# A change to a kernel

A Trainium2 kernel in raw Bass. Each change is traced through the code before it is run; then its result is given, and at the end why.

## The inputs

The reference program's inputs, by name, type and shape:

~~~text
x: float32 [32, 64, 512]
ctx_4096: float32 [32, 64, 512]
L0_xattn_Wq: float32 [64, 64]
L0_xattn_bq: float32 [64]
L0_xattn_Wk: float32 [64, 64]
L0_xattn_bk: float32 [64]
L0_xattn_Wv: float32 [64, 64]
L0_xattn_bv: float32 [64]
L0_xattn_Wo: float32 [64, 64]
L0_xattn_bo: float32 [64]
L0_ffn_w_gate: float32 [1376, 512]
L0_ffn_w_up: float32 [1376, 512]
L0_ffn_w_down: float32 [512, 1376]
L0_ffn_s_gate: float32 [1]
L0_ffn_s_up: float32 [1]
L0_ffn_s_down: float32 [1]
L1_xattn_Wq: float32 [512, 64]
L1_xattn_Wk: float32 [512, 64]
L1_xattn_Wv: float32 [512, 64]
L1_xattn_Wo: float32 [64, 512]
L1_xattn_bo: float32 [64]
L1_xattn_g: float32 [1, 64, 1]
L1_ffn_W: float32 [512, 512]
L1_ffn_b: float32 [512]
L1_ffn_A: float32 [512, 32]
L1_ffn_Bmat: float32 [32, 512]
L1_ffn_LiMEs: float32 [8, 32]
~~~

## The kernel

This version passes the check below. Parts that the changes do not touch are left out, as marked.

~~~python
import math
from contextlib import ExitStack
import concourse.bass as bass
from concourse import mybir
from concourse.alu_op_type import AluOpType as ALU
F32, F16, BF16 = mybir.dt.float32, mybir.dt.float16, mybir.dt.bfloat16
ACT = mybir.ActivationFunctionType
X = mybir.AxisListType.X
P = 128
D = 64
L = 512
HEADS = L // D
NC = L // P
BATCHES = 32
TILES = BATCHES * D // P
HALF = (slice(0, D), slice(D, P))
FF = 1376
# ... lines 18 to 21 left out
ROUND = 12582912.0
SQRT7 = math.sqrt(7.0)
LN_SCALE = 24
def chunk(ap, c, n=P):
    return ap[:, c * n:(c + 1) * n]
def exists(i, n):
    return not isinstance(i, int) or 0 <= i < n
def wait(eng, sem, value):
    if not isinstance(value, int) or value > 0:
        eng.wait_ge(sem, value)
def hold(eng, sem, value, passed):
    if not isinstance(value, int) or value > 0:
        eng.wait_ge(sem, value)
        eng.sem_inc(passed, 1)
def sweep(eng, step, n, tail):
    step(0, 0, 0)
    step(1, 1, 0)
    with eng.Fori(1, n // 2 - 1) as j:
        step(2 * j, 0, j)
        step(2 * j + 1, 1, j)
    for i in range(n - 2, n + tail):
        step(i, i % 2, i // 2)
class Shared:
    pass
class Scope:
    def __init__(self, nc, ctx, tag):
        self.nc, self.ctx, self.tag = nc, ctx, tag
    def sb(self, name, shape, dt=F32):
        return self.ctx.enter_context(self.nc.sbuf_tensor(f"{self.tag}_{name}", shape, dt))
    def ps(self, name, shape, dt=F32):
        return self.ctx.enter_context(self.nc.psum_tensor(f"{self.tag}_{name}", shape, dt))
    def sem(self, name):
        return self.ctx.enter_context(self.nc.semaphore(f"{self.tag}_{name}"))
# ... lines 55 to 65 left out
def row_rstd(k, n, start):
# ... lines 67 to 79 left out
    def on_scalar(act):
# ... lines 81 to 83 left out
        act.activation(r.y[:, :], r.ln[:, :], ACT.Exp, scale=-0.5).then_inc(r.y_ok, 1)
    return on_vector, on_scalar
def setup(nc, a, k):
    with ExitStack() as ctx:
# ... lines 88 to 100 left out
        ps = [s.ps(f"ps{i}", [P, 512]) for i in range(8)]
        zero_ok = s.sem("zero_ok")
        ident_ok = s.sem("ident_ok")
        const_ok = s.sem("const_ok")
        x_in = [s.sem(f"x_in{i}") for i in range(4)]
        w_in = s.sem("w_in")
        stat_ok = s.sem("stat_ok")
        mv_ok = s.sem("mv_ok")
        tr = s.sem("tr")
        out0 = s.sem("out0")
        out1 = s.sem("out1")
        row_ok = s.sem("row_ok")
# ... lines 113 to 116 left out
        def _(sp):
            xv = a["x"].rearrange("(t b) d l -> (b d) t l", b=2)
            g = TILES // 4
            for i in range(4):
                sp.dma_start(k.x[:, g * i:g * i + g, :], xv[:, g * i:g * i + g, :]).then_inc(x_in[i], 16)
            sp.wait_ge(zero_ok, 3)
            for n, w in enumerate((a["Wq0"], a["Wk0"], a["Wv0"], a["Wo0"])):
                for h in range(2):
                    sp.dma_start(wbd[HALF[h], n, h * D:(h + 1) * D], w).then_inc(w_in, 16)
                    loads.append(1)
        @block.scalar
        def _(act):
# ... lines 129 to 133 left out
            load(bsmall[0:1, 1, :], a["bk0"].unsqueeze(0))
            load(brow[0:1, 2, :], a["b1"].unsqueeze(0))
            for h in range(2):
                load(k.bv2[HALF[h], :], a["bv0"].unsqueeze(1))
                load(k.bo2[HALF[h], :], a["bo0"].unsqueeze(1))
                load(k.bo1[HALF[h], :], a["bo1"].unsqueeze(1))
                load(k.g8[HALF[h], :], a["g1"].rearrange("a d b -> (a d) b"))
# ... lines 141 to 146 left out
            for q in range(4):
                load(k.A4[:, :, q * RANK:(q + 1) * RANK], a["A1"].rearrange("(c p) r -> p c r", p=P))
                load(bm[q * RANK:(q + 1) * RANK, :], a["Bm1"])
                load(k.limes4[q * RANK:q * RANK + EXPERTS, :, :],
                     a["Li1"].unsqueeze(1).broadcast_to([EXPERTS, 4, RANK]))
            with nc.allow_non_contiguous_dma(reason="256 numbers"):
                load(k.limesT[:, :], a["Li1"].rearrange("e r -> r e"))
            for n, w in enumerate((a["sg"], a["su"], a["sd"])):
                load(k.ffs[:, n:n + 1], w.unsqueeze(0).broadcast_to([P, 1]))
            n_in = 16 * (8 + len(loads))
            for n, w in enumerate((k.wq_hi, k.wk_hi)):
                act.wait_ge(tr, 3 + n)
                act.activation(w[:, :], ps[2 + n][:, :], ACT.Copy).then_inc(out1, 1)
            act_x(act)
            for i in range(NC):
                act.wait_ge(tr, 6 + i)
                act.activation(k.WT[:, i, :], ps[(5, 6, 7, 0)[i]][:, :], ACT.Copy).then_inc(out1, 1)
        n_in = 16 * (8 + 3 + 8 + 4 + 3 + 12 + 1 + 3)
        @block.gpsimd
        def _(pool):
            pool.memset(k.ident[:, :], 0.0).then_inc(zero_ok, 1)
            pool.memset(wbd[:, :, :], 0.0).then_inc(zero_ok, 1)
            pool.memset(k.ind[:, :], 0.0).then_inc(zero_ok, 1)
            pool.wait_ge(zero_ok, 3)
            pool.affine_select(out=k.ident[:, :], in_=k.ident[:, :], compare_op=ALU.not_equal, fill=1.0, base=0,
                               pattern=[[-1, P]], channel_multiplier=1).then_inc(ident_ok, 1)
            iv = k.ind[0:32, :].rearrange("p (h d) -> p h d", h=HEADS)
            pool.affine_select(out=iv, in_=iv, compare_op=ALU.not_equal, fill=1.0, base=0,
                               pattern=[[-1, HEADS], [0, D]], channel_multiplier=1).then_inc(ident_ok, 1)
# ... lines 176 to 191 stand in the diff
                              ALU.add).then_inc(const_ok, 1)
            for t in range(TILES):
                if t % 4 == 0:
                    dve.wait_ge(x_in[t // 4], 16)
                dve.bn_stats(stats[:, t, :], k.x[:, t, :]).then_inc(stat_ok, 1)
            for t in range(TILES):
                dve.wait_ge(stat_ok, t + 1)
                dve.bn_aggr(k.mv[:, t, :], stats[:, t, :]).then_inc(mv_ok, 1)
            vec_x(dve)
            dve.wait_ge(w_in, n_in)
            dve.tensor_scalar(k.g8[:, :], k.g8[:, :], math.sqrt(D), None, ALU.mult).then_inc(row_ok, 1)
            for n in range(2):
                dve.tensor_copy(brow[0:1, n, :].rearrange("p (c d) -> p c d", d=D),
                                bsmall[0:1, n, :].unsqueeze(1).broadcast_to([1, L // D, D])).then_inc(row_ok, 1)
# ... lines 206 to 208 left out
            dve.tensor_tensor(rest[:, :, :], brow[:, :, :], part[:, :, :], ALU.subtract).then_inc(row_ok, 1)
# ... lines 210 to 214 left out
            for n in range(3):
                dve.tensor_copy(k.bias_rows[n][32:33, :], part[0:1, n, :]).then_inc(row_ok, 1)
                dve.tensor_tensor(k.bias_rows[n][64:65, :], rest[0:1, n, :], part[0:1, n, :],
                                  ALU.subtract).then_inc(row_ok, 1)
            dve.tensor_scalar(bm[:, :], bm[:, :], 16.0 / RANK, None, ALU.mult).then_inc(row_ok, 1)
            dve.wait_ge(row_ok, 16)
            dve.tensor_copy(k.bm_parts[:, :], bm[:, :]).then_inc(row_ok, 1)
            dve.wait_ge(row_ok, 17)
            dve.tensor_tensor(k.bm_parts[D:P, :], bm[D:P, :], k.bm_parts[D:P, :], ALU.subtract).then_inc(row_ok, 1)
            dve.wait_ge(tr, 1)
            dve.tensor_copy(k.wT0[:, :, :], ps[0][:, :].rearrange("p (n m) -> p n m", n=4)).then_inc(out0, 1)
            dve.wait_ge(tr, 2)
            dve.tensor_copy(wo1T[:, :, :], ps[1][:, 0:NC * D].rearrange("p (n m) -> p n m", n=NC)).then_inc(out0, 1)
            for n, (hi, lo) in enumerate(((k.wq_hi, k.wq_lo), (k.wk_hi, k.wk_lo))):
                dve.wait_ge(out1, n + 1)
# ... lines 230 to 238 stand in the diff
            pe.wait_ge(w_in, n_in)
            for n in range(4):
                mm = pe.transpose(chunk(ps[0], n), wbd[:, n, :], k.ident[:, :])
            mm.then_inc(tr, 1)
            for c in range(NC):
                mm = pe.transpose(ps[1][:, c * D:(c + 1) * D], chunk(wo1, c), k.ident[0:D, 0:D])
            mm.then_inc(tr, 1)
            for n in range(2):
                for c in range(NC):
                    mm = pe.transpose(chunk(ps[2 + n], c), wdup[:, n, c, :], k.ident[:, :])
                mm.then_inc(tr, 1)
            pe.wait_ge(out0, 2)
            for h in range(HEADS):
                r = HALF[h % 2]
                mm = pe.matmul(ps[(4, 1)[h % 2]][0:D, h * D:(h + 1) * D], wv1[r, h // 2, :], wo1T[r, h // 2, :],
                               start=True, stop=True)
            mm.then_inc(tr, 1)
            for i in range(NC):
                if i == 3:
                    pe.wait_ge(out0, 1)
                for o in range(NC):
                    mm = pe.transpose(chunk(ps[(5, 6, 7, 0)[i]], o), w_nat[:, o, i * P:(i + 1) * P], k.ident[:, :])
                mm.then_inc(tr, 1)
def attention0(nc, a, k):
    with ExitStack() as ctx:
# ... lines 264 to 270 left out
        mx = s.sb("mx", [P, HEADS])
        sh = s.sb("sh", [P, L])
        ex = s.sb("ex", [P, L])
        sm = s.sb("sm", [P, HEADS])
        rs = s.sb("rs", [P, HEADS])
# ... lines 276 to 279 left out
        ag_ok = s.sem("ag_ok")
        psQ, psK, psV, psS, psW, psO = (s.ps("ps" + n, [P, 512]) for n in "QKVSWO")
        (zero_ok, xn_ok, q_ps, k_ps, v_ps, s_ps, w_ps, o_ps, q_ok, k_ok, v_ok, mx_ok, sh_ok, ex_ok, sm_ok, rs_ok, pn_ok,
         wp_ok, x_ok, st_ok, mv_ok, ab_ok) = (s.sem(n) for n in (
             "zero_ok xn_ok q_ps k_ps v_ps s_ps w_ps o_ps q_ok k_ok v_ok mx_ok sh_ok ex_ok sm_ok rs_ok pn_ok "
             "wp_ok x_ok st_ok mv_ok ab_ok").split())
        ctx_in = [s.sem(f"ctx_in{p}") for p in range(2)]
# ... lines 287 to 290 left out
        def _(sp):
            def step(i, p, j):
                wait(sp, v_ps, i - 1)
                sp.dma_start(ctx_n[p][:, :], nat[i]).then_inc(ctx_in[p], 16)
                for r in range(2):
                    for b in range(2):
                        sp.dma_start(ctx_h[p][HALF[r], b], par[i, r, :, b]).then_inc(ctx_in[p], 16)
            sweep(sp, step, TILES, 0)
        @block.gpsimd
        def _(pool):
            for buf in (k_t, v_h[0], v_h[1]):
                pool.memset(buf[:, :, :, :, :], 0.0).then_inc(zero_ok, 1)
            def step(i, p, j):
                pool.wait_ge(rs_ok, i + 1)
                pool.tensor_tensor(pn[:, :].rearrange("p (h e) -> p h e", h=HEADS),
                                   ex[:, :].rearrange("p (h e) -> p h e", h=HEADS),
                                   rs[:, :].unsqueeze(2).broadcast_to([P, HEADS, D]), ALU.mult).then_inc(pn_ok, 1)
            sweep(pool, step, TILES, 0)
        @block.vector
        def _(dve):
# ... lines 311 to 313 left out
            def step(i, p, j):
                t = i - 1
                if exists(t, TILES):
                    dve.wait_ge(s_ps, t + 1)
                    s3 = psS[:, :].rearrange("p (h e) -> p h e", h=HEADS)
                    dve.tensor_reduce(mx[:, :], s3, X, ALU.max).then_inc(mx_ok, 1)
                    dve.wait_ge(mx_ok, t + 1)
                    dve.tensor_tensor(sh[:, :].rearrange("p (h e) -> p h e", h=HEADS), s3,
                                      mx[:, :].unsqueeze(2).broadcast_to([P, HEADS, D]), ALU.subtract).then_inc(sh_ok, 1)
                if exists(i, TILES):
                    dve.wait_ge(k_ps, i + 1)
                    wait(dve, k_ok, 2 * i)
                    dve.wait_ge(zero_ok, 3)
                    for r in range(2):
                        dve.tensor_copy(k_t[HALF[r], :, :, r, :],
                                        psK[HALF[r], :].rearrange("p (c b e) -> p b c e", b=2, e=D)).then_inc(k_ok, 1)
                if exists(t, TILES):
# ... lines 331 to 334 left out
                    dve.reciprocal(rs[:, :], sm[:, :]).then_inc(rs_ok, 1)
# ... lines 336 to 345 left out
        def _(act):
            def step(i, p, j):
                t = i - 1
                if exists(t, TILES):
                    act.wait_ge(sh_ok, t + 1)
                    wait(act, pn_ok, t)
                    act.activation(ex[:, :], sh[:, :], ACT.Exp, scale=D ** -0.5).then_inc(ex_ok, 1)
                if exists(i, TILES):
                    act.wait_ge(q_ps, i + 1)
                    act.activation(q_t[:, :], psQ[:, :], ACT.Copy).then_inc(q_ok, 1)
                    act.wait_ge(v_ps, i + 1)
                    act.wait_ge(zero_ok, 3)
                    for r in range(2):
                        act.activation(v_h[p][HALF[r], :, :, r, :],
                                       psV[HALF[r], :].rearrange("p (b c e) -> p b c e", b=2, e=D), ACT.Identity,
                                       bias=k.bv2[HALF[r], :]).then_inc(v_ok, 1)
                if exists(t, TILES):
                    act.wait_ge(w_ps, t + 1)
                    act.activation(wp[:, :], psW[:, :], ACT.Copy).then_inc(wp_ok, 1)
                    act.wait_ge(mv_ok, t + 1)
                    hold(act, ab_ok, t, k.passed)
                    act.activation(dump[:, :], k.x[:, t, :], ACT.Abs, scale=-1.0, bias=k.mv[:, t, 0:1],
                                   accum_out=k.xabs[:, bass.ds(t, 1)]).then_inc(ab_ok, 1)
            sweep(act, step, TILES, 1)
        @block.tensor
        def _(pe):
            def step(i, p, j):
                t = i - 1
                if exists(i, TILES):
# ... lines 375 to 377 left out
                    for c in range(NC):
                        mm = pe.matmul(chunk(psQ, c), chunk(xn[p], c), k.wT0[:, 0, :], start=False, stop=True,
                                       skip_group_check=True)
# ... lines 381 to 415 left out
def ternary_weights(nc, a, k, raw, raw_in):
    with ExitStack() as ctx:
# ... lines 418 to 426 left out
        psM = s.ps("psM", [P, 512])
        psT = [s.ps(f"psT{i}", [P, 512]) for i in range(6)]
        (abs_ok, pad_ok, sum_ps, mean_ok, den_ok, inv_ok, q1_ok, q2_ok, t_ps, ev_v, ev_a, sc_ok) = (s.sem(n) for n in (
            "abs_ok pad_ok sum_ps mean_ok den_ok inv_ok q1_ok q2_ok t_ps ev_v ev_a sc_ok").split())
# ... lines 431 to 443 left out
        for j in range(FFC):
            rows = min(P, FF - j * P)
# ... lines 446 to 453 left out
        def _(act):
# ... lines 455 to 460 left out
            for g, (n, blocks, rows, dst, width) in enumerate(groups):
                if g % 2:
                    act.wait_ge(t_ps, g + 1)
                    act.activation(dst, psT[g % 6][0:rows, 0:width], ACT.Identity,
                                   bias=k.m_minus[0:rows, :]).then_inc(ev_a, 1)
# ... lines 466 to 515 left out
def feed_forward(nc, a, k):
    with ExitStack() as ctx:
# ... lines 518 to 534 left out
        psG = [s.ps(f"psG{i}", [P, 512]) for i in range(2)]
        psU = [s.ps(f"psU{i}", [P, 512]) for i in range(2)]
        psT = [s.ps(f"psT{i}", [P, 512]) for i in range(2)]
# ... lines 538 to 547 left out
        def _(dve):
# ... lines 549 to 558 left out
            def step(i, p, j):
# ... lines 560 to 571 left out
                if exists(t, TILES):
                    for n in (1, 2):
# ... lines 574 to 579 left out
                        else:
                            q = psT[(NG * (1 - p) + n) % 2]
                            dve.tensor_scalar(hq[:, js[0]:js[0] + 2, :].rearrange("p a b -> p (a b)"), q[:, 0:2 * P],
                                              ROUND, None, ALU.subtract).then_inc(hq_v, 1)
                            last = FF - (FFC - 1) * P
                            dve.tensor_scalar(hq[0:last, FFC - 1, :], q[0:last, 2 * P:3 * P], ROUND, None,
                                              ALU.subtract).then_inc(hq_v, 1)
                if exists(i, TILES):
                    dve.wait_ge(h_ok, NB * i + NB)
                    dve.tensor_reduce(gm[:, :], h[:, :], X, ALU.max, apply_absolute_value=True).then_inc(gm_ok, 1)
# ... lines 590 to 594 left out
                    dve.reciprocal(gi[:, :], gd[:, :]).then_inc(gi_ok, 1)
# ... lines 596 to 610 left out
        def _(act):
            def step(i, p, j):
                t = i - 1
                if exists(i, TILES):
                    for n, (f0, f1) in enumerate(FFB):
                        q = (NB * p + n) % 2
                        hold(act, g_ps, NB * i + n + 1, k.passed)
                        act.activation(r1[q][:, 0:f1 - f0], psG[q][:, 0:f1 - f0], ACT.Relu,
                                       scale=k.sg[:, bass.ds(i, 1)]).then_inc(r1_ok, 1)
                        act.wait_ge(r1_ok, NB * i + n + 1)
                        wait(act, h_ok, NB * i + n - 1)
                        act.activation(r2[q][:, 0:f1 - f0], r1[q][:, 0:f1 - f0], ACT.Square).then_inc(r2_ok, 1)
                if exists(t, TILES):
                    act.wait_ge(t_ps, NG * t + 1)
                    act.activation(hq[:, 0:4, :].rearrange("p a b -> p (a b)"), psT[(NG * (1 - p)) % 2][:, :],
                                   ACT.Identity, bias=k.m_minus[:, :]).then_inc(hq_a, 1)
                if exists(i, TILES):
                    act.wait_ge(qs_ok, i + 1)
                    wait(act, t_ps, NG * i)
                    act.activation(hr[:, :], h[:, :], ACT.Identity, scale=qs[:, :],
                                   bias=k.m_round[:, :]).then_inc(hr_ok, 1)
            sweep(act, step, TILES, 1)
        @block.tensor
        def _(pe):
# ... lines 635 to 640 left out
            def step(i, p, j):
                t = i - 1
                if exists(i, TILES):
                    pe.wait_ge(xq_ok, i + 1)
                    for n, (f0, f1) in enumerate(FFB):
# ... lines 646 to 650 left out
                        mm.then_inc(g_ps, 1)
                        wait(pe, h_ok, NB * i + n - 1)
                        for c in range(NC):
                            mm = pe.matmul(psU[q][:, 0:f1 - f0], chunk(xq[p], c), k.wuT[:, c, f0:f1], start=c == 0,
# ... lines 655 to 658 left out
                if exists(t, TILES):
                    pe.wait_ge(hr_ok, t + 1)
                    for n, js in enumerate(TG):
# ... lines 662 to 667 left out
                        for m in js:
                            w = min(P, FF - m * P)
                            mm = pe.transpose(psT[(NG * (1 - p) + n) % 2][0:w, (m - js[0]) * P:(m - js[0] + 1) * P],
                                              hr[:, m * P:m * P + w], k.ident[:, :])
                        mm.then_inc(t_ps, 1)
# ... lines 673 to 680 left out
            sweep(pe, step, TILES, 1)
def split_shift(dve, m, part, rest, sems, n):
    p_ok, r_ok = sems
    w = m.shape[2]
    dve.tensor_scalar(part[:, :, 0:w], m, -1.0, None, ALU.mult).then_inc(p_ok, 1)
    dve.wait_ge(p_ok, 3 * n + 1)
    dve.scalar_tensor_tensor(out=rest, in0=m, scalar=-1.0, in1=part[:, :, 0:w], op0=ALU.mult,
                             op1=ALU.subtract).then_inc(r_ok, 1)
    dve.wait_ge(r_ok, n + 1)
    dve.tensor_copy(part[:, :, 32:32 + w], rest).then_inc(p_ok, 1)
    dve.wait_ge(p_ok, 3 * n + 2)
    dve.tensor_tensor(part[:, :, 64:64 + w], rest, part[:, :, 32:32 + w], ALU.subtract).then_inc(p_ok, 1)
def key_side(nc, a, k):
    with ExitStack() as ctx:
# ... lines 695 to 841 stand in the diff
        xn = s.sb("xn", [P, L])
        xs = [s.sb(f"xs{h}", [P, L], F16) for h in range(2)]
        mq = s.sb("mq", [P, NC, HEADS])
        mpart = s.sb("mpart", [P, NC, 96], BF16)
        mrest = s.sb("mrest", [P, NC, HEADS])
        mT = s.sb("mT", [96, L], BF16)
        eq = [s.sb(f"eq{i}", [P, L]) for i in range(NC)]
        qn = [s.sb(f"qn{i}", [P, L]) for i in range(NC)]
        lq = s.sb("lq", [P, NC, HEADS])
        rq = s.sb("rq", [P, NC, HEADS])
# ... lines 852 to 859 left out
        ag_ok = s.sem("ag_ok")
        psQ = [s.ps(f"psQ{i}", [P, 512]) for i in range(NC)]
        psR = s.ps("psR", [P, 1024], BF16)
        psX = [s.ps(f"psX{i}", [P, 512]) for i in range(2)]
        psF = s.ps("psF", [P, 512])
        (init_ok, xn_ok, hi_ok, lo_ok, q_ps, mq_ok, part_ok, rest_ok, r_ps, mT_ok, f_ps, eq_ok, lq_ok, rq_ok, qn_ok,
         x_ps, qT_ok, msb_ok, o_ps, y_ok, sq_ok, ss_ps, ln_ok, inv_ok, z_ok, x_ok, st_ok, mv_ok) = (s.sem(n) for n in (
             "init_ok xn_ok hi_ok lo_ok q_ps mq_ok part_ok rest_ok r_ps mT_ok f_ps eq_ok lq_ok rq_ok qn_ok "
             "x_ps qT_ok msb_ok o_ps y_ok sq_ok ss_ps ln_ok inv_ok z_ok x_ok st_ok mv_ok").split())
        vec_x, act_x = row_rstd(k, 2, lambda e: None)
        block = s.block()
        def heads(ap):
            return ap.rearrange("p (h d) -> p h d", h=HEADS)
        @block.vector
        def _(dve):
            def low(b, h):
                dve.wait_ge(hi_ok, b + 1)
                dve.tensor_tensor(xs[h][HALF[1 - h], :], xn[HALF[h], :], xs[h][HALF[h], :],
                                  ALU.subtract).then_inc(lo_ok, 1)
            def queries_max(b):
                for c in range(NC):
                    dve.wait_ge(q_ps, NC * b + c + 1)
                    dve.tensor_reduce(mq[:, c, :], heads(psQ[c][:, :]), X, ALU.max).then_inc(mq_ok, 1)
                dve.wait_ge(mq_ok, NC * b + NC)
                wait(dve, r_ps, b)
                split_shift(dve, mq[:, :, :], mpart, mrest[:, :, :], (part_ok, rest_ok), b)
            def step(b, h, t):
                if h == 0 and exists(t + 1, TILES):
                    normed(t + 1)
                if exists(b, BATCHES):
                    matrix(b, h)
                    for c in range(NC):
                        dve.wait_ge(eq_ok, NC * b + c + 1)
                        dve.tensor_reduce(lq[:, c, :], heads(eq[c][:, :]), X, ALU.add).then_inc(lq_ok, 1)
                    dve.wait_ge(lq_ok, NC * b + NC)
                    wait(dve, qn_ok, NC * b)
                    dve.reciprocal(rq[:, :, :], lq[:, :, :]).then_inc(rq_ok, 1)
                if exists(b + 1, BATCHES):
                    queries_max(b + 1)
                if h == 0 and exists(t + 1, TILES):
                    low(b + 2, 0)
                    low(b + 3, 1)
                u = t - 1
                if h == 1 and exists(u, TILES):
                    result(u)
# ... lines 905 to 913 left out
            def normed(t):
                wait(dve, lo_ok, 2 * t)
                wait(dve, hi_ok, 2 * t)
                dve.tensor_scalar(xn[:, :], k.x[:, t, :], k.mv[:, t, 0:1], k.rstd[:, bass.ds(t, 1)], ALU.subtract,
                                  ALU.mult).then_inc(xn_ok, 1)
            def matrix(b, h):
                wait(dve, o_ps, b - 1)
                dve.tensor_scalar(m_sb[h][:, :, :], k.M[:, b, :, :], 1.0, None, ALU.mult).then_inc(msb_ok, 1)
            dve.memset(mpart[:, :, :], 0.0).then_inc(init_ok, 1)
            dve.wait_ge(init_ok, 1)
# ... lines 924 to 930 left out
        def _(pool):
            def step(b, h, t):
                for c in range(NC):
                    pool.wait_ge(rq_ok, b + 1)
                    wait(pool, x_ps, NC * (b - 1) + c + 1)
                    pool.tensor_tensor(heads(qn[c][:, :]), heads(eq[c][:, :]),
                                       rq[:, c, :].unsqueeze(2).broadcast_to([P, HEADS, D]), ALU.mult).then_inc(qn_ok, 1)
            sweep(pool, step, BATCHES, 0)
        @block.scalar
        def _(act):
            def high(b, h, t):
                act.wait_ge(xn_ok, t + 1)
                wait(act, q_ps, NC * (b - 1))
                act.activation(xs[h][HALF[h], :], xn[HALF[h], :], ACT.Copy).then_inc(hi_ok, 1)
            def shift(b):
                act.wait_ge(r_ps, b + 1)
                act.activation(mT[:, :], psR[0:96, 0:L], ACT.Copy).then_inc(mT_ok, 1)
            def transposed(b, c):
                act.wait_ge(x_ps, NC * b + c + 1)
                wait(act, o_ps, b)
                act.activation(qT[:, :, c * P:(c + 1) * P], psX[c % 2][:, :].rearrange("p (j n) -> p j n", j=NC),
                               ACT.Copy).then_inc(qT_ok, 1)
            def step(b, h, t):
                for c in range(NC):
                    if exists(b, BATCHES):
                        act.wait_ge(f_ps, NC * b + c + 1)
                        wait(act, qn_ok, NC * (b - 1) + c + 1)
                        act.activation(eq[c][:, :], psQ[c][:, :], ACT.Exp).then_inc(eq_ok, 1)
                    if exists(b - 1, BATCHES):
                        transposed(b - 1, c)
                if h == 0 and exists(t + 1, TILES):
                    high(b + 2, 0, t + 1)
                    high(b + 3, 1, t + 1)
                if exists(b + 1, BATCHES):
                    shift(b + 1)
                if h == 0 and exists(t - 1, TILES):
                    u = t - 1
                    act.wait_ge(o_ps, b)
                    wait(act, z_ok, u)
                    act.activation(y[:, :], psF[:, :], ACT.Identity, bias=k.bo1[:, :]).then_inc(y_ok, 1)
                    act.activation(sq[:, :], psF[:, :], ACT.Square, bias=k.bo1[:, :]).then_inc(sq_ok, 1)
                    act.wait_ge(ss_ps, u + 1)
                    act.activation(ln[:, :], psF[:, :], ACT.Ln, scale=2.0 ** LN_SCALE).then_inc(ln_ok, 1)
                    act.wait_ge(ln_ok, u + 1)
                    act.activation(inv[:, :], ln[:, :], ACT.Exp, scale=-0.5, bias=k.half_ln[:, :]).then_inc(inv_ok, 1)
# ... lines 976 to 981 left out
        def _(pe):
# ... lines 983 to 988 left out
            def shift(b):
                pe.wait_ge(part_ok, 3 * b + 3)
                wait(pe, mT_ok, b)
                for c in range(NC):
                    mm = pe.transpose(psR[0:96, c * P:(c + 1) * P], mpart[:, c, :], k.ident16[:, :])
                mm.then_inc(r_ps, 1)
            def step(b, h, t):
                if exists(b, BATCHES):
                    pe.wait_ge(mT_ok, b + 1)
                    for c in range(NC):
                        pe.matmul(psQ[c][:, :], chunk(mT, c), k.ind[0:96, :], start=False, stop=True,
                                  skip_group_check=True).then_inc(f_ps, 1)
# ... lines 1001 to 1027 left out
def projection(nc, a, k):
    with ExitStack() as ctx:
# ... lines 1030 to 1032 left out
        psT = [s.ps(f"psT{i}", [P, 512]) for i in range(2)]
        psH = [s.ps(f"psH{i}", [P, 512]) for i in range(2)]
        psZ = [s.ps(f"psZ{i}", [P, 512]) for i in range(2)]
        t_ps, xs_ok, xT_ok, z_ps, z_ok, h_ps, hs_ok, x_ok = (s.sem(n) for n in (
# ... lines 1037 to 1041 left out
            def step(i, p, j):
                act.wait_ge(t_ps, i + 1)
                act.activation(xT[p][:, :, :].rearrange("p a b -> p (a b)"), psT[p][:, :], ACT.Copy).then_inc(xT_ok, 1)
                act.wait_ge(z_ps, i + 1)
                act.activation(k.zT[:, i, :], psZ[p][:, 0:P], ACT.Copy).then_inc(z_ok, 1)
# ... lines 1047 to 1054 left out
            def step(i, p, j):
                if exists(i + 2, TILES):
                    normed(i + 2, p)
                dve.wait_ge(h_ps, i + 1)
                dve.tensor_scalar(k.Hs[:, i, :], psH[p][:, 0:EXPERTS], 1.0, None, ALU.mult).then_inc(hs_ok, 1)
                dve.tensor_tensor(k.x[:, i, :], psH[p][:, :], k.x[:, i, :], ALU.add).then_inc(x_ok, 1)
# ... lines 1061 to 1072 left out
            def step(i, p, j):
                if exists(i + 1, TILES):
                    up(i + 1, 1 - p)
                pe.wait_ge(xT_ok, i + 1)
                wait(pe, z_ok, i - 1)
                for c in range(NC):
                    mm = pe.matmul(psZ[p][:, 0:P], k.A4[:, c, :], xT[p][:, c, :], start=c == 0, stop=c == NC - 1)
                mm.then_inc(z_ps, 1)
                wait(pe, hs_ok, i - 1)
                wait(pe, x_ok, i - 1)
                pe.matmul(psH[p][:, :], k.ones[:, :], k.bias_rows[2][:, :], start=True, stop=False)
                for c in range(NC):
                    mm = pe.matmul(psH[p][:, :], xT[p][:, c, :], k.WT[:, c, :], start=False, stop=c == NC - 1)
                mm.then_inc(h_ps, 1)
            up(0, 0)
            sweep(pe, step, TILES, 0)
def experts(nc, a, k):
    TE = [P, TILES, EXPERTS]
    with ExitStack() as ctx:
# ... lines 1092 to 1117 left out
        def _(dve):
# ... lines 1119 to 1167 left out
            for q in range(4):
                dve.tensor_copy(wT[:, q, :].rearrange("p (n two) -> p n two", two=2),
                                w4[:, q].broadcast_to([P, D, 2])).then_inc(wT_ok, 1)
# ... lines 1171 to 1178 left out
            for g in (1, 3):
                q = slice(g * RANK, (g + 1) * RANK)
                dve.tensor_tensor(zs[q, :], zp[q, :], zs[q, :], ALU.subtract).then_inc(z_fin, 1)
            def step(i, p, j):
                dve.wait_ge(d_ps, i + 1)
                wait(dve, store[p], 16 * j)
                dve.tensor_tensor(outb[p][:, :], psD[p][:, :], k.x[:, i, :], ALU.add).then_inc(o_ok, 1)
            sweep(dve, step, TILES, 0)
        @block.scalar
        def _(act):
            act.wait_ge(done_v, 3)
            act.activation(e[:, :, :], lg[:, :, :], ACT.Exp).then_inc(act_ok, 1)
            act.wait_ge(done_v, 4)
            act.activation(w[:, :, :], u[:, :, :], ACT.Exp, scale=-2.0).then_inc(act_ok, 1)
        @block.sync
        def _(sp):
            def step(i, p, j):
                sp.wait_ge(o_ok, i + 1)
                sp.dma_start(out[i], outb[p][:, :]).then_inc(store[p], 16)
            sweep(sp, step, TILES, 0)
            for p in range(2):
                sp.wait_ge(store[p], 16 * TILES // 2)
        @block.tensor
        def _(pe):
# ... lines 1203 to 1207 left out
            pe.transpose(psB[0:2, 0:P], mx2[:, :], k.ident[:, :]).then_inc(a_ps, 1)
# ... lines 1209 to 1211 left out
            for q in range(4):
                mm = pe.transpose(chunk(psB, q), wf[:, 4 * q:4 * q + 4, :].rearrange("p a b -> p (a b)"), k.ident[:, :])
# ... lines 1214 to 1222 left out
            for t in range(TILES):
                if t >= 2:
                    pe.wait_ge(o_ok, t - 1)
                pe.matmul(psD[t % 2][:, :], chunk(zs, t), k.bm_parts[:, :], start=True, stop=True).then_inc(d_ps, 1)
def program(nc, a):
    with ExitStack() as ctx:
        s = Scope(nc, ctx, "all")
        k = Shared()
        k.x = s.sb("x_res", [P, TILES, L])
        k.mv = s.sb("mv", [P, TILES, 2])
        k.rstd = s.sb("rstd", [P, TILES])
        k.rs = Shared()
        k.rs.v, k.rs.ln, k.rs.y, k.rs.t = (s.sb("rs_" + n, [P, TILES]) for n in ("v", "ln", "y", "t"))
        k.rs.v_ok, k.rs.ln_ok, k.rs.y_ok, k.rs.t_ok, k.rs.rstd_ok = (
            s.sem("rs_" + n) for n in ("v_ok", "ln_ok", "y_ok", "t_ok", "rstd_ok"))
        k.passed = s.sem("passed")
# ... lines 1239 to 1244 stand in the diff
        k.odd = s.sb("odd", [P, 1])
        k.m_round = s.sb("m_round", [P, 1])
        k.m_minus = s.sb("m_minus", [P, 1])
        k.half_ln = s.sb("half_ln", [P, 1])
        k.bias_rows = [s.sb(f"bias_rows{i}", [P, L], BF16) for i in range(3)]
# ... lines 1250 to 1256 stand in the diff
        k.limes4 = s.sb("limes4", [P, 4, RANK])
        k.limesT = s.sb("limesT", [RANK, EXPERTS])
        k.ffs = s.sb("ffs", [P, 3])
        k.ffw = s.sb("ffw", [P, 3])
        k.s4, k.sg, k.su, k.su_abs, k.sd = (s.sb(n, [P, TILES]) for n in ("s4", "sg", "su", "su_abs", "sd"))
        setup(nc, a, k)
        with ExitStack() as ctx_ff:
            f = Scope(nc, ctx_ff, "all")
            k.wgT = f.sb("wgT", [P, NC, FF], BF16)
            k.wuT = f.sb("wuT", [P, NC, FF], BF16)
            k.wdT = f.sb("wdT", [P, FFC, L], BF16)
            with ExitStack() as ctx_raw:
                w = Scope(nc, ctx_raw, "all")
                raw = [w.sb("raw_g", [P, FFC, L]), w.sb("raw_u", [P, FFC, L]), w.sb("raw_d", [P, NC, FF])]
                raw_in = [w.sem(f"raw_in{n}") for n in range(3)]
# ... lines 1272 to 1283 left out
        with ExitStack() as ctx_c:
            c = Scope(nc, ctx_c, "all")
            k.M = c.sb("M", [P, BATCHES, NC, D])
# ... lines 1287 to 1312 left out
~~~

## The check

Each version is built for the chip and then run in the instruction-level simulator with its race detector on. The run must end, and the outputs must be finite and agree with the reference within bounds. A version can fail by a data race, a semaphore race, a deadlock, NaN or inf, wrong values, a read of memory that it has not written, or a refusal by the build. The simulator fills memory that was never written with NaN and refuses most reads of bytes that still belong to an earlier tile. The race detector takes semaphore waits and drains, with what follows from them, as order. Queue order serves between TensorE's matmuls and transposes, except in the row-tile case below; on another engine it does not order a compute instruction's write after an earlier compute instruction's read, whatever the distance. It also counts as data races, when nothing orders them, two engines on one PSUM bank and 32-partition quadrant, reads included; two matmuls from different row tiles of one tiling mode into one bank and quadrant; and two Pool instructions in which different Q7 cores both read or both write the same 16 partitions, the cores being counted from each operand's start partition. A wait on an engine's compute instruction covers its earlier compute instructions. Most reads of SBUF or PSUM bytes last written under another tensor's name are refused, padding included.

## Change 1, to the kernel above

~~~diff
--- before.py
+++ after.py
@@ -176,16 +176,15 @@
         @block.vector
         def _(dve):
             for buf, value in ((k.ones, 1.0), (k.bias_rows[0], 0.0), (k.bias_rows[1], 0.0), (k.bias_rows[2], 0.0),
-                               (k.blk, 0.0), (k.m_round, ROUND), (k.m_minus, -ROUND), (k.half_ln, 0.5 * LN_SCALE * math.log(2.0)),
-                               (k.wv_wo, 0.0)):
+                               (k.blk, 0.0), (k.m_round, ROUND), (k.m_minus, -ROUND), (k.half_ln, 0.5 * LN_SCALE * math.log(2.0))):
                 ap = buf[:, :] if len(buf.shape) == 2 else buf[:, :, :]
                 dve.memset(ap, value).then_inc(const_ok, 1)
-            dve.wait_ge(const_ok, 9)
+            dve.wait_ge(const_ok, 8)
             for h in range(2):
                 dve.memset(k.blk[HALF[h], h * D:(h + 1) * D], 1.0).then_inc(const_ok, 1)
-            dve.memset(k.wv_wo[D:D + 1, :, D:D + 1], 1.0).then_inc(const_ok, 1)
             dve.wait_ge(ident_ok, 2)
             dve.tensor_copy(k.ident16[:, :], k.ident[:, :]).then_inc(const_ok, 1)
+            dve.tensor_copy(k.ident_h[:, :], k.ident[:, :]).then_inc(const_ok, 1)
             for g in (1, 2):
                 dve.tensor_copy(k.ind[32 * g:32 * g + 32, :], k.ind[0:32, :]).then_inc(const_ok, 1)
             dve.tensor_reduce(k.odd[:, :], k.ident[:, :].rearrange("p (n two) -> p two n", two=2)[:, 1, :], X,
@@ -230,9 +229,10 @@
                 dve.tensor_tensor(lo[:, :], ps[2 + n][:, :], hi[:, :], ALU.subtract).then_inc(out0, 1)
             dve.wait_ge(tr, 5)
             for r in range(2):
-                dve.tensor_scalar(k.wv_wo[0:D, r:HEADS:2, 0:D],
-                                  ps[(4, 1)[r]][0:D, :].rearrange("p (h m) -> p h m", h=HEADS)[:, r:HEADS:2, :],
-                                  D ** -0.5, None, ALU.mult).then_inc(out0, 1)
+                for rows in HALF:
+                    dve.tensor_scalar(k.wv_wo[rows, r:HEADS:2, :],
+                                      ps[(4, 1)[r]][0:D, :].rearrange("p (h m) -> p h m", h=HEADS)[:, r:HEADS:2, :],
+                                      D ** -0.5, None, ALU.mult).then_inc(out0, 1)
         @block.tensor
         def _(pe):
             pe.wait_ge(ident_ok, 1)
@@ -695,147 +695,164 @@
         s = Scope(nc, ctx, "keys")
         cf = s.sb("cf", [P, L])
         cs = [s.sb(f"cs{h}", [P, L], F16) for h in range(2)]
-        cT = s.sb("cT", [P, NC, 2, D + 1])
-        mk = s.sb("mk", [P, NC, 1])
-        mpart = s.sb("mpart", [P, NC, 96], BF16)
-        mrest = s.sb("mrest", [P, NC, 1])
-        mT = s.sb("mT", [96, L], BF16)
-        ek = [s.sb(f"ek{i}", [P, L]) for i in range(NC)]
-        gT = s.sb("gT", [D + 1, L])
+        cT = [s.sb(f"cT{h}", [P, NC, P], F16) for h in range(2)]
+        mk = s.sb("mk", [P, NC])
+        ek = [s.sb(f"ek{h}", [P, NC, L]) for h in range(2)]
+        le = [s.sb(f"le{h}", [P, NC]) for h in range(2)]
+        e_hi = s.sb("e_hi", [P, NC, L], F16)
+        e_lo = s.sb("e_lo", [P, NC, L], F16)
+        gT = s.sb("gT", [P, L])
         rl = s.sb("rl", [P, NC])
-        psC = s.ps("psC", [P, 512])
-        ps1 = [s.ps(f"ps1_{i}", [P, 512]) for i in range(2)]
-        ps2 = [s.ps(f"ps2_{i}", [P, 512]) for i in range(2)]
+        psC = s.ps("psC", [P, NC, P], F16)
+        psK = [s.ps(f"psK{i}", [P, 512]) for i in range(2)]
+        psT = [s.ps(f"psT{i}", [P, 512]) for i in range(2)]
         psG = s.ps("psG", [P, 512])
-        psM = s.ps("psM", [P, NC, P])
-        psR = s.ps("psR", [P, 1024], BF16)
-        (init_ok, c_in, hi_ok, lo_ok, c_ps, cT_ok, k1_ps, mk_ok, part_ok, rest_ok, r_ps, mT_ok, k2_ps, ek_ok, g_ps,
-         gT_ok, m_ps, rl_ok, M_ok) = (s.sem(n) for n in (
-             "init_ok c_in hi_ok lo_ok c_ps cT_ok k1_ps mk_ok part_ok rest_ok r_ps mT_ok k2_ps ek_ok g_ps "
-             "gT_ok m_ps rl_ok M_ok").split())
+        psM = s.ps("psM", [P, NC, D])
+        (c_in, hi_ok, lo_ok, c_ps, cT_ok, k_ps, mk_ok, ek_ok, t_ps, ehi_ok, elo_ok, g_ps, gT_ok, m_ps, rl_ok,
+         M_ok) = (s.sem(n) for n in (
+             "c_in hi_ok lo_ok c_ps cT_ok k_ps mk_ok ek_ok t_ps ehi_ok elo_ok g_ps gT_ok m_ps rl_ok M_ok").split())
         block = s.block()
         nat = a["ctx"].rearrange("(t b) d l -> t (b d) l", b=2)
         @block.sync
         def _(sp):
             def step(t, p, j):
                 wait(sp, lo_ok, 2 * t)
-                wait(sp, c_ps, t)
                 sp.dma_start(cf[:, :], nat[t]).then_inc(c_in, 16)
             sweep(sp, step, TILES, 0)
         @block.gpsimd
         def _(pool):
             def step(b, h, t):
-                pool.wait_ge(c_in, 16 * t + 16)
+                hold(pool, c_in, 16 * t + 16, k.passed)
                 r = HALF[h]
-                hold(pool, k2_ps, NC * (b - 1), k.passed)
+                hold(pool, k_ps, NC * (b - 1), k.passed)
+                hold(pool, c_ps, b - 1, k.passed)
                 pool.tensor_scalar(cs[h][r, :], cf[r, :], 1.0, 0.0, ALU.mult, ALU.add).then_inc(hi_ok, 1)
             sweep(pool, step, BATCHES, 0)
         @block.vector
         def _(dve):
-            dve.memset(mpart[:, :, :], 0.0).then_inc(init_ok, 1)
-            dve.memset(cT[:, :, :, D:D + 1], 1.0).then_inc(init_ok, 1)
-            dve.wait_ge(init_ok, 1)
-            def keys_max(b):
-                for c in range(NC):
-                    dve.wait_ge(k1_ps, NC * b + c + 1)
-                    wait(dve, rest_ok, b)
-                    dve.tensor_reduce(mk[:, c, :], ps1[c % 2][:, :], X, ALU.max).then_inc(mk_ok, 1)
-                dve.wait_ge(mk_ok, NC * b + NC)
-                wait(dve, r_ps, b)
-                split_shift(dve, mk[:, :, :], mpart, mrest[:, :, :], (part_ok, rest_ok), b)
             def low(b, h):
                 dve.wait_ge(hi_ok, b + 1)
                 dve.tensor_tensor(cs[h][HALF[1 - h], :], cf[HALF[h], :], cs[h][HALF[h], :],
                                   ALU.subtract).then_inc(lo_ok, 1)
+            def keys_max(b, c):
+                dve.wait_ge(k_ps, NC * b + c + 1)
+                wait(dve, ek_ok, NC * (b - 1) + c + 1)
+                dve.tensor_reduce(mk[:, c:c + 1], psK[c % 2][:, :], X, ALU.max, negate=True).then_inc(mk_ok, 1)
+            def exp_low(b, j):
+                dve.wait_ge(ehi_ok, NC * b + j + 1)
+                wait(dve, g_ps, b)
+                dve.tensor_tensor(e_lo[:, j, :], psT[j % 2][:, :], e_hi[:, j, :], ALU.subtract).then_inc(elo_ok, 1)
+            def sums(b, h):
+                dve.wait_ge(ek_ok, NC * b + NC)
+                wait(dve, M_ok, b)
+                dve.reciprocal(rl[:, :], le[h][:, :]).then_inc(rl_ok, 1)
+            def matrix(b, h):
+                dve.wait_ge(rl_ok, b + 1)
+                dve.wait_ge(m_ps, b + 1)
+                dve.tensor_tensor(k.M[:, b, :, :], psM[:, :, :], rl[:, :].unsqueeze(2).broadcast_to([P, NC, D]),
+                                  ALU.mult).then_inc(M_ok, 1)
             def step(b, h, t):
-                if exists(b + 1, BATCHES):
-                    keys_max(b + 1)
-                if exists(b + 2, BATCHES):
-                    low(b + 2, h)
-                dve.wait_ge(m_ps, b + 1)
-                dve.reciprocal(rl[:, :], psM[:, :, D]).then_inc(rl_ok, 1)
-                dve.wait_ge(rl_ok, b + 1)
-                dve.tensor_tensor(k.M[:, b, :, :], psM[:, :, 0:D], rl[:, :].unsqueeze(2).broadcast_to([P, NC, D]),
-                                  ALU.mult).then_inc(M_ok, 1)
-            low(0, 0)
-            low(1, 1)
-            keys_max(0)
-            sweep(dve, step, BATCHES, 0)
+                if exists(b - 1, BATCHES):
+                    sums(b - 1, 1 - h)
+                for c in range(NC):
+                    if exists(b + 1, BATCHES):
+                        keys_max(b + 1, c)
+                    if exists(b, BATCHES):
+                        exp_low(b, c)
+                    if c == 1 and exists(b - 1, BATCHES):
+                        matrix(b - 1, 1 - h)
+                if exists(b + 3, BATCHES):
+                    low(b + 3, 1 - h)
+            for b in range(3):
+                low(b, b % 2)
+                if b == 0:
+                    for c in range(NC):
+                        keys_max(0, c)
+            sweep(dve, step, BATCHES, 1)
         @block.scalar
         def _(act):
-            act.wait_ge(init_ok, 2)
-            def transposed(t):
-                act.wait_ge(c_ps, t + 1)
-                act.activation(cT[:, :, :, 0:D], psC[:, :].rearrange("p (c b d) -> p c b d", c=NC, b=2),
-                               ACT.Copy).then_inc(cT_ok, 1)
-            def shift(b):
-                act.wait_ge(r_ps, b + 1)
-                act.activation(mT[:, :], psR[0:96, 0:L], ACT.Copy).then_inc(mT_ok, 1)
+            def transposed(b, h):
+                act.wait_ge(c_ps, b + 1)
+                wait(act, g_ps, b - 1)
+                act.activation(cT[h][:, :, :], psC[:, :, :], ACT.Copy).then_inc(cT_ok, 1)
+            def exponentials(b, h, c):
+                act.wait_ge(mk_ok, NC * b + c + 1)
+                wait(act, t_ps, NC * (b - 1))
+                wait(act, rl_ok, b - 1)
+                act.activation(ek[h][:, c, :], psK[c % 2][:, :], ACT.Exp, bias=mk[:, c:c + 1],
+                               accum_out=le[h][:, c:c + 1]).then_inc(ek_ok, 1)
             def step(b, h, t):
                 for c in range(NC):
-                    act.wait_ge(k2_ps, NC * b + c + 1)
-                    act.activation(ek[c][:, :], ps2[c % 2][:, :], ACT.Exp).then_inc(ek_ok, 1)
-                act.wait_ge(g_ps, b + 1)
-                act.activation(gT[:, :], psG[0:D + 1, :], ACT.Copy).then_inc(gT_ok, 1)
-                if exists(b + 1, BATCHES):
-                    if h == 1:
-                        transposed(t + 1)
-                    shift(b + 1)
-            transposed(0)
-            shift(0)
+                    if exists(b, BATCHES):
+                        act.wait_ge(t_ps, NC * b + c + 1)
+                        wait(act, g_ps, b)
+                        act.activation(e_hi[:, c, :], psT[c % 2][:, :], ACT.Copy).then_inc(ehi_ok, 1)
+                    if exists(b + 1, BATCHES):
+                        exponentials(b + 1, 1 - h, c)
+                if exists(b, BATCHES):
+                    if exists(b + 1, BATCHES):
+                        transposed(b + 1, 1 - h)
+                    act.wait_ge(g_ps, b + 1)
+                    wait(act, m_ps, b)
+                    act.activation(gT[:, :], psG[:, :], ACT.Copy).then_inc(gT_ok, 1)
+            for c in range(NC):
+                exponentials(0, 0, c)
+            transposed(0, 0)
             sweep(act, step, BATCHES, 0)
         @block.tensor
         def _(pe):
-            def context(t):
-                pe.wait_ge(c_in, 16 * t + 16)
-                for c in range(NC):
-                    mm = pe.transpose(chunk(psC, c), chunk(cf, c), k.ident[:, :])
+            def context(b, h):
+                pe.wait_ge(lo_ok, b + 1)
+                wait(pe, cT_ok, b)
+                for c in range(NC):
+                    mm = pe.transpose(psC[:, c, :], chunk(cs[h], c), k.ident_h[:, :])
                 mm.then_inc(c_ps, 1)
-            def keys_for_max(b, h):
+            def keys(b, h, c):
                 pe.wait_ge(lo_ok, b + 1)
-                for c in range(NC):
-                    wait(pe, mk_ok, NC * b + c - 1)
-                    pe.matmul(ps1[c % 2][:, :], chunk(k.wk_hi, c), cs[h][:, :], start=True, stop=False)
-                    pe.matmul(ps1[c % 2][:, :], chunk(k.wk_lo, c), cs[h][:, :], start=False,
-                              stop=True).then_inc(k1_ps, 1)
-            def shift(b):
-                pe.wait_ge(part_ok, 3 * b + 3)
-                for c in range(NC):
-                    mm = pe.transpose(psR[0:96, c * P:(c + 1) * P], mpart[:, c, :], k.ident16[:, :])
-                mm.then_inc(r_ps, 1)
-            def step(b, h, t):
-                pe.wait_ge(mT_ok, b + 1)
-                if h == 0:
-                    pe.wait_ge(cT_ok, t + 1)
-                for c in range(NC + 1):
-                    if c < NC:
-                        wait(pe, ek_ok, NC * b + c - 1)
-                        pe.matmul(ps2[c % 2][:, :], k.ones[0:96, :], mT[:, :], start=True, stop=False)
-                        pe.matmul(ps2[c % 2][:, :], chunk(cs[h], c), k.wk_hi[:, :], start=False, stop=False)
-                        pe.matmul(ps2[c % 2][:, :], chunk(cs[h], c), k.wk_lo[:, :], start=False,
-                                  stop=True).then_inc(k2_ps, 1)
-                    if c > 0:
-                        pe.wait_ge(ek_ok, NC * b + c)
-                        if c == 1:
-                            wait(pe, gT_ok, b)
-                        mm = pe.matmul(psG[0:D + 1, :], cT[:, c - 1, h, :], ek[c - 1][:, :], start=c == 1, stop=c == NC)
-                mm.then_inc(g_ps, 1)
-                if exists(b + 1, BATCHES):
-                    if h == 1:
-                        context(t + 1)
-                    keys_for_max(b + 1, 1 - h)
+                wait(pe, ek_ok, NC * b + c - 1)
+                pe.matmul(psK[c % 2][:, :], chunk(k.wk_hi, c), cs[h][:, :], start=True, stop=False)
+                pe.matmul(psK[c % 2][:, :], chunk(k.wk_lo, c), cs[h][:, :], start=False, stop=True).then_inc(k_ps, 1)
+            def turn(b, h, j):
+                pe.wait_ge(ek_ok, NC * b + NC)
+                wait(pe, elo_ok, NC * b + j - 1)
+                for c in range(NC):
+                    mm = pe.transpose(chunk(psT[j % 2], c), chunk(ek[h][:, c, :], j), k.ident[:, :])
+                mm.then_inc(t_ps, 1)
+            def gather(b, h, j):
+                if j == 0:
+                    pe.wait_ge(cT_ok, b + 1)
+                    wait(pe, gT_ok, b)
+                pe.wait_ge(elo_ok, NC * b + j + 1)
+                pe.matmul(psG[:, :], cT[h][:, j, :], e_hi[:, j, :], start=j == 0, stop=True, skip_group_check=True)
+                mm = pe.matmul(psG[HALF[h], :], cT[h][:, j, h * D:(h + 1) * D], e_lo[:, j, :], start=False, stop=True,
+                               skip_group_check=True)
+                if j == NC - 1:
+                    mm.then_inc(g_ps, 1)
+            def matrix(b):
                 pe.wait_ge(gT_ok, b + 1)
                 wait(pe, M_ok, b)
                 for n in range(HEADS):
-                    mm = pe.matmul(psM[HALF[n % 2], n // 2, 0:D + 1], gT[:, n * D:(n + 1) * D], k.wv_wo[:, n, :],
+                    mm = pe.matmul(psM[HALF[n % 2], n // 2, :], gT[:, n * D:(n + 1) * D], k.wv_wo[:, n, :],
                                    start=True, stop=True)
-                    if n == HEADS // 2 - 1 and exists(b + 1, BATCHES):
-                        shift(b + 1)
                 mm.then_inc(m_ps, 1)
-            context(0)
-            keys_for_max(0, 0)
-            shift(0)
-            sweep(pe, step, BATCHES, 0)
+            def step(b, h, t):
+                for c in range(NC):
+                    if exists(b, BATCHES):
+                        turn(b, h, c)
+                    if exists(b + 1, BATCHES):
+                        keys(b + 1, 1 - h, c)
+                    if exists(b, BATCHES) and c > 0:
+                        gather(b, h, c - 1)
+                    if c == 0 and exists(b - 1, BATCHES):
+                        matrix(b - 1)
+                if exists(b, BATCHES):
+                    if exists(b + 1, BATCHES):
+                        context(b + 1, 1 - h)
+                    gather(b, h, NC - 1)
+            for c in range(NC):
+                keys(0, 0, c)
+            context(0, 0)
+            sweep(pe, step, BATCHES, 1)
 def query_side(nc, a, k):
     with ExitStack() as ctx:
         s = Scope(nc, ctx, "query")
@@ -1239,6 +1256,7 @@
         k.xabs = s.sb("xabs", [P, TILES])
         k.ident = s.sb("ident", [P, P])
         k.ident16 = s.sb("ident16", [P, P], BF16)
+        k.ident_h = s.sb("ident_h", [P, P], F16)
         k.ones = s.sb("ones", [P, P], BF16)
         k.ind = s.sb("ind", [P, L], BF16)
         k.blk = s.sb("blk", [P, P])
@@ -1250,7 +1268,7 @@
         k.bv2, k.bo2, k.bo1, k.g8 = (s.sb(n, [P, 1]) for n in ("bv2", "bo2", "bo1", "g8"))
         k.wT0 = s.sb("wT0", [P, 4, P])
         k.wq_hi, k.wq_lo, k.wk_hi, k.wk_lo = (s.sb(n, [P, L], F16) for n in ("wq_hi", "wq_lo", "wk_hi", "wk_lo"))
-        k.wv_wo = s.sb("wv_wo", [D + 1, HEADS, D + 1])
+        k.wv_wo = s.sb("wv_wo", [P, HEADS, D])
         k.WT = s.sb("WT", [P, NC, L])
         k.A4 = s.sb("A4", [P, NC, P])
         k.bm_parts = s.sb("bm_parts", [P, L], F16)
~~~

### Trace

1. The diff in order, without judgement.
 - setup DVE: the `k.wv_wo` memsets go, `wait_ge(const_ok, 9)` becomes 8, and a copy `k.ident_h` is added.
 - setup end: `k.wv_wo` is written in both halves, four increments of `out0` instead of two.
 - key_side buffers: `cT` is two F16 tiles, `ek` two [P, NC, L], and `le`, `e_hi`, `e_lo`, `gT` are new or reshaped. PSUM becomes psC (F16), psK ×2, psT ×2, psG, psM.
 - sync: the `c_ps` wait is removed. gpsimd: a `c_ps` wait is added.
 - DVE: `low`, `keys_max`, `exp_low`, `sums`, `matrix`, tail 1, with `low(b + 3, 1 - h)`.
 - ACT: `transposed`, `exponentials`, the e_hi copy, gT.
 - PE: `context`, `keys`, `turn`, `gather`, `matrix`, tail 1.
 - program: `k.ident_h` F16 is allocated and `k.wv_wo` becomes [P, HEADS, D].

2. setup constants. The memset list holds ones, three bias_rows, blk, m_round, m_minus and half_ln: eight increments, matching `wait_ge(const_ok, 8)`. `k.ident_h` is written after `ident_ok` reaches 2, before key_side reads it. The remaining `const_ok` users are increments.

3. `k.wv_wo`. Each `tensor_scalar` reads one PSUM operand on partitions 0-63 and writes 64 partitions starting at 0 or 64. The wait `tr` 5 covers the PE writes, and later transposes go to ps 5, 6, 7, 0, not 4 or 1. With r = 0, 1 and both halves, all heads and 128 rows are written. This closes.

4. Does the new arithmetic match? `psK` is [feature, position]. `tensor_reduce(..., negate=True)` gives minus the maximum as the Exp bias, and `accum_out` gives the sum per feature. `turn` transposes position chunk j of all four feature chunks to [position, 512 features]. `gather` sums cT against e_hi over hi and low rows, plus the hi rows against e_lo. The duplicated `wv_wo` rows add hi and low in the K = 128 product. `rl` is [P, NC], with feature chunk c = n // 2 and half n % 2, as psM is. The values agree up to the product of the two low parts.

5. psG accumulation. The first matmul at j = 0 has `start=True` over all 128 partitions; the second writes `HALF[h]` with `start=False`. The Trainium skill's PSUM page says a matmul without `first_mm` adds where the bit is set, and the first matmul set it. One group is open in the bank. It closes.

6. Buffer reuse, first trips. `keys(b,h,c)` waits `ek_ok` 4b+c-1, so psK's use two earlier is finished, the maximum included, since the exponential waited `mk_ok`. `turn` waits `elo_ok` 4b+j-1, which likewise frees psT. Pool's write of cs[h] for b waits `k_ps` 4(b-1) and `c_ps` b-1, so keys and context of b-2 are done. `cf` is reloaded after `lo_ok` 2t, and PE no longer reads it, so the removed `c_ps` wait is not needed there. `exponentials` waits `t_ps` 4(b-1) and `rl_ok` b-1, freeing ek[h] and le[h]. `transposed` waits `g_ps` b-1, freeing cT[h]. e_hi and e_lo wait `g_ps` b.

7. Start-up and step 0. DVE does low(0), the maxima of batch 0, low(1), low(2). low(2) needs `hi_ok` 3; Pool needs `c_in` 32 (sync waits `lo_ok` 2, present), `k_ps` 4 and `c_ps` 1. PE gives these in its prologue. In step 0, PE turn(0,0,0) gives `t_ps` 1, ACT e_hi gives `ehi_ok` 1, keys(1,1,0) gives `k_ps` 5, DVE gives `mk_ok` 5 and then `elo_ok` 1, and ACT gives `ek_ok` 5. At the end, context(1,1) raises `c_ps` to 2, so Pool can give `hi_ok` 4 and low(3,1) passes. Step 0 moves on.

8. Step 1 and a middle trip. sums(0) waits `ek_ok` 4. PE matrix(0) waits `gT_ok` 1, which ACT gave after `g_ps` 1. DVE matrix(0) waits `m_ps` 1. low(4,0) waits `hi_ok` 5: sync has `lo_ok` 4, `k_ps` is 12, and `c_ps` 3 comes from context(2,0). The same pattern repeats with each b.

9. The last loop trips. `sweep` with n = 32 runs steps 0 and 1, then `eng.Fori(1, n // 2 - 1)`, j = 1..14, and then Python steps from i = 30. So the loop covers b = 2..29. Can the guards stop anything inside it? `exists` is `not isinstance(i, int) or 0 <= i < n`: inside the loop b is an expression of the register j, so every guard is true and its body is emitted unconditionally. Each guarded offset must therefore be valid up to b = 29.

10. Offsets against that bound. `b + 1` reaches 30 and `b - 1` is at least 1: both are real batches. `exists(b + 3, BATCHES)` in the DVE step reaches 32 at j = 14, h = 1, while the batches are 0..31. The guard does not remove it. So `low(32, 0)` is issued at the end of step 29.

11. What low(32, 0) does: `dve.wait_ge(hi_ok, b + 1)` is a wait for 33. `hi_ok` is incremented only by Pool's `tensor_scalar`, once a step, in `sweep(pool, step, BATCHES, 0)`: 2 + 28 + 2 = 32 increments. Might another line raise it? It is key_side's own semaphore and has no other `then_inc`. The count tops out at 32 and the wait is never met. The removed code used `low(b + 2, h)`, which at b = 29 is batch 31, so its bound held.

12. Consequence. Pool's last batches are fed: low(30) and low(31) run at b = 27 and 28. DVE then stands at step 29. ACT and PE pass into step 30, need `mk_ok` and `elo_ok` from DVE, and stop there. The block cannot end.

13. Other places, briefly. psC and psM hold 1 KiB of data per partition, and the code printed does not show how the allocator places them; no verdict rests on it. SBUF growth in key_side is about 14 KiB, with the feed-forward weights in a scope that has ended.

14. Weighing: accesses and values close up to batch 29. The wait for `hi_ok` 33 occurs on every schedule and is met before any output is written. The forecast is a hang in key_side on the Vector queue, at the last trip of its loop.

Verdict before the run: it deadlocks (chance of passing: 3 in 100).

### Result

The version deadlocked.

~~~text
DeadlockException: Deadlock detected!
simulate(): machine quiescent with 10 timeline(s) still parked — deadlock:
  The program has branches, so an instruction said to be still to come may never run.
  Core 0: DVE is stuck at I-2773 (TensorTensor, kernel.py:735): keys_hi_ok (Sem184) is 32 and must be >= 33. Everything found on this core that adds to it has run; PL I-2577 (TensorScalarPtr, kernel.py:729) is the last in program order.
  Core 0: SP is stuck at I-3534 (EventSemaphore, just after kernel.py:720): barrier_Pool_Activation_PE_DVE_SP_release (Sem97) is 0 and must be >= 1. PL I-3537 (EventSemaphore, just before kernel.py:953) would add 4, but comes 1 instruction after I-3536, where PL is stuck; 3 more instructions would add to it.
  Core 0: ACT is stuck at I-3014 (EventSemaphore, just before kernel.py:782): keys_mk_ok (Sem189) is 124 and must be >= 125. DVE I-2675 (TensorReduce, kernel.py:740) adds 1 on each pass of its loop, and DVE is stuck in that loop at I-2773; 11 more instructions would add to it.
  Core 0: PL is stuck at I-3536 (EventSemaphore, just before kernel.py:953): barrier_Pool_Activation_PE_DVE_SP_gather (Sem96) is 1 and must be >= 4. SP I-4652 (Drain) would add 1, but comes 1 instruction after I-3534, where SP is stuck; 14 more instructions would
~~~

## Trying a fix

Steps 9 to 11 found it: DVE at I-2773 waits for `keys_hi_ok` 33 with 32 reached, the wait of `low(32, 0)`. A repair must keep the loop's last batch at 31: `low(b + 2, h)`, with only `low(0)` and `low(1)` before the sweep.

~~~diff
--- before.py
+++ after.py
@@ -762,7 +762,7 @@
                     if c == 1 and exists(b - 1, BATCHES):
                         matrix(b - 1, 1 - h)
-                if exists(b + 3, BATCHES):
-                    low(b + 3, 1 - h)
-            for b in range(3):
+                if exists(b + 2, BATCHES):
+                    low(b + 2, h)
+            for b in range(2):
                 low(b, b % 2)
                 if b == 0:
~~~

Two calls before the sweep and thirty inside it give each batch one `low`; the loop ends at 31. `low(b + 2, h)` needs keys and context of batch b, both earlier than step b's turns, and precedes the keys of b + 2 in PE step b + 1, so no cycle appears. The hidden risks are the tail, a race reported late, and psC and psM with half a bank of data each. They weigh less than the closed counts. Chance of passing: 84 in 100.

The patched version passed the check.

The run confirms that the block ends and that outputs and races pass with `low` two batches ahead; the patched version was not run on a chip. The patch cures the fault and keeps the new arithmetic and buffers. It gives up the third batch of look-ahead. That could stay if `sweep` ended its register loop one trip sooner and ran those steps in Python, which no run tested.

## Why change 1 failed

`sweep` leaves the loop variable a register expression, and `exists` returns true for anything that is not an int. An offset inside the loop is therefore safe only if it stays in range at the loop's smallest and largest index; the Python steps before and after the loop are the ones a guard can trim. The earlier kernel's offset of two met that bound. A chip would hang too: the Trainium skill's page on debugging hangs lists an unsatisfiable semaphore wait as a cause (not run).

The trace in hindsight. Steps 9 to 11 decided it and hold. Step 12 also holds: the message shows ACT short of `mk_ok` 125, the first maximum of batch 31, which belongs to step 30.

Recounted: `low(3, 1)` needs `c_ps` 2 and `k_ps` 8; `low(4, 0)` needs `hi_ok` 5, `k_ps` 12 and `c_ps` 3; SBUF growth is 14576 bytes, near the stated 14 KiB.

The call of `key_side` is left out, but it writes `k.M`, which is allocated after `setup` is called and after the `ctx_ff` scope has ended; this bears out step 2's "before key_side reads it" and step 13's ended scope. Step 14's "before any output is written" rests on call lines left out. The patched version, which keeps the new arithmetic and buffers, settles in the simulator the doubts of steps 3 to 6 and the PSUM placement of step 13.

To carry over. When a software-pipelined step gains a longer look-ahead, take the largest index the register loop reaches and check that each offset stays in range there, because `exists` passes everything that is not an int; then compare the wait with the total increments.
